# A change to a kernel

A Trainium2 kernel in raw Bass. Each change is traced through the code before it is run; then its result is given, and at the end why.

## The inputs

From the reference program:

~~~python
kernel_name = 'mk_adj_resnorm_d4_adj_r2_6e0825'
~~~

The reference program's inputs, by name, type and shape:

~~~text
x: float32 [8, 1024, 64]
adj: float32 [1024, 1024]
L0_gnn_H: float32 [1024, 64]
L0_gnn_W: float32 [64, 64]
L0_gnn_W_ind: float32 [64, 64]
L0_gnn_a_node: float32 [64]
L0_gnn_a_gn: float32 [64]
L0_gnn_a_ge: float32 [64]
L0_gnn_fcW: float32 [64, 128]
L0_gnn_fcb: float32 [128]
L0_gnn_av: float32 [128]
L1_gnn_Wh: float32 [8, 64, 128]
L1_gnn_bh: float32 [8, 128]
L1_gnn_W_out: float32 [1024, 64]
L1_gnn_b_out: float32 [64]
L2_gnn_intervention_value: float32 [1, 64]
L2_gnn_W1: float32 [64, 128]
L2_gnn_b1: float32 [64]
L2_gnn_W2: float32 [64, 64]
L2_gnn_b2: float32 [64]
L3_gnn_W: float32 [64, 64]
L3_gnn_a: float32 [128]
~~~

## The kernel

This version passes the check below. Parts that the changes do not touch are left out, as marked.

~~~python
from contextlib import ExitStack
import numpy as np
import concourse.bass as bass
from concourse import mybir
F32 = mybir.dt.float32
F16 = mybir.dt.float16
BF16 = mybir.dt.bfloat16
I32 = mybir.dt.int32
ACT = mybir.ActivationFunctionType
ALU = mybir.AluOpType
AX = mybir.AxisListType
P = 128
B, N, D = 8, 1024, 64
NT = N // P
HEADS, HID = 8, 128
E = 64
HALF = 512
NEG = -1.0e30
LOWEST = -3.0e38
SPLIT = 4096.0
# ... lines 21 to 24 left out
class Mem:
    def __init__(self, nc, ctx, tag=""):
        self.nc, self.ctx, self.tag, self.sems = nc, ctx, tag, []
    def sb(self, name, shape, dt=F32):
        return self.ctx.enter_context(self.nc.sbuf_tensor(self.tag + name, shape, dt))
    def ps(self, name, shape, dt=F32):
        return self.ctx.enter_context(self.nc.psum_tensor(self.tag + name, shape, dt))
    def sem(self, name):
        if not self.sems:
            self.ctx.callback(self.clear)
        self.sems.append(self.nc.alloc_semaphore(self.tag + name))
        return self.sems[-1]
# ... lines 37 to 39 left out
def cols(i, width=P):
    return slice(i * width, (i + 1) * width)
def apart(eng, c):
    eng.sem_inc(c["passed"], 1)
# ... lines 44 to 50 left out
            def _(pool):
                pool.memset(c["ident"][:, :], 0.0).then_inc(zeroed, 1)
                pool.wait_ge(zeroed, 1)
                pool.affine_select(out=c["ident"][:, :], in_=c["ident"][:, :], compare_op=ALU.not_equal, fill=1.0,
                                   base=0, pattern=[[-1, P]], channel_multiplier=1).then_inc(built, 1)
                pool.wait_ge(built, 1)
                pool.tensor_copy(c["ident16"][:, :], c["ident"][:, :]).then_inc(built, 1)
                pool.wait_ge(built, 2)
def load(nc, pairs, tag):
    with ExitStack() as ctx:
        loaded = Mem(nc, ctx).sem("loaded_" + tag)
        with nc.Block() as block:
            @block.sync
            def _(sp):
                for dst, src in pairs:
                    sp.dma_start(dst, src).then_inc(loaded, 16)
                sp.wait_ge(loaded, 16 * len(pairs))
def layer_norm(nc, X, tag, pairs=(), out=None):
    CH = 4
    with ExitStack() as ctx:
# ... lines 71 to 77 left out
        S = {k: m.sem("ln_" + k + tag) for k in ("sum", "mean", "centred", "centred_pool", "squared", "square_sum",
                                                 "var", "std", "rstd", "done", "done_pool", "stored")}
        loaded = m.sem("ln_loaded" + tag)
# ... lines 81 to 84 left out
        def rows(k, part):
            return x[:, k * G + part.start:k * G + part.stop, :]
        DVE, POOL = slice(0, GD), slice(GD, G)
        with nc.Block() as block:
# ... lines 89 to 103 left out
            def _(dve):
# ... lines 105 to 123 left out
                def scale(k):
# ... lines 125 to 138 left out
            def _(pool):
# ... lines 140 to 143 left out
                def scale(k):
# ... lines 145 to 154 left out
            def _(act):
                for k in range(CH + 1):
                    if k < CH:
                        act.wait_ge(S["centred"], k + 1)
                        act.wait_ge(S["centred_pool"], k + 1)
                        act.activation(sq[:, k, :, :], rows(k, slice(0, G)), ACT.Square).then_inc(S["squared"], 1)
                    if k:
                        act.wait_ge(S["var"], k)
                        act.activation(std[:, k - 1, :], var[:, k - 1, :], ACT.Sqrt).then_inc(S["std"], 1)
def l0_prepare(nc, w, X, st):
    LANES = 2
    with ExitStack() as ctx:
# ... lines 167 to 175 left out
        h_neg = m.sb("h_neg", [P, NT, E])
        avb = m.sb("avb", [P, P])
        def lanes(name, shape):
            return [m.sb(f"{name}{l}", shape) for l in range(LANES)]
# ... lines 180 to 187 left out
        he_ = lanes("he", [P, E])
# ... lines 189 to 191 left out
        psN_ = [m.ps(f"psN{l}", [P, N]) for l in range(LANES)]
        psP_ = [m.ps(f"psP{l}", [P, N]) for l in range(LANES)]
        def each_lane(eng, steps, ahead=()):
            def pair(b, last=False):
                for step in steps:
                    if step in ahead and last:
                        continue
                    for l in range(LANES):
                        step(b + l + (LANES if step in ahead else 0), l)
            for step in ahead:
                for l in range(LANES):
                    step(l, l)
            with eng.Fori(0, B // LANES - 1) as i:
                pair(LANES * i)
            pair(B - LANES, last=True)
        loaded = m.sem("l0_loaded")
        xb_loaded = [m.sem(f"l0_xb_loaded{l}") for l in range(LANES)]
        pro = {k: m.sem("l0_" + k) for k in ("avec", "L_ps", "masks", "avb")}
        S = {k: m.sem("l0_" + k) for k in (
# ... lines 211 to 214 left out
        c_stored = [m.sem(f"l0_c_stored{l}") for l in range(LANES)]
        with nc.Block() as block:
            @block.sync
            def _(sp):
                n = 0
                for dst, src in ((W2[:, 0:D], w["W0"]), (W2[:, D:2 * D], w["W0"]),
# ... lines 221 to 231 stand in the diff
                        .then_inc(xb_loaded[l], 16)
                def store_c(b, l):
                    sp.wait_ge(S["batch"], b + 1 + LANES)
                    sp.dma_start(st["crows"][bass.ds(E * b, E), :], cT_[l][:, :]).then_inc(c_stored[l], 16)
                each_lane(sp, [load_x, store_c], ahead=(load_x,))
                for l in range(LANES):
                    sp.wait_ge(c_stored[l], 16 + 16 * B // LANES)
# ... lines 239 to 245 stand in the diff
                dve.tensor_scalar(out=avec[:, 1, :], in0=ones[0:D, :], scalar1=wvec[:, 1:2], scalar2=None,
                                  op0=ALU.mult).then_inc(pro["avec"], 1)
                dve.tensor_scalar(out=avb[:, :], in0=ones[:, :], scalar1=st["av"][:, 0:1], scalar2=None,
                                  op0=ALU.mult).then_inc(pro["avb"], 1)
                dve.tensor_scalar(out=hT_neg[:, :], in0=hT_neg[:, :], scalar1=0.0, scalar2=NEG,
                                  op0=ALU.is_le, op1=ALU.mult).then_inc(pro["masks"], 1)
                dve.tensor_scalar(out=h_neg[:, :, :], in0=h_neg[:, :, :], scalar1=0.0, scalar2=NEG,
                                  op0=ALU.is_le, op1=ALU.mult).then_inc(pro["masks"], 1)
                dve.wait_ge(pro["L_ps"], 1)
                dve.tensor_copy(Lnode[:, :], psN_[0][0:D, 0:P]).then_inc(pro["masks"], 1)
                dve.tensor_copy(Lgate[:, :], psN_[0][0:D, P:2 * P]).then_inc(pro["masks"], 1)
# ... lines 257 to 275 left out
                def agg(b, l):
                    dve.wait_ge(S["agg_ps"], b + 1)
                    dve.tensor_copy(agT_[l][:, 0, :], psN_[l][:, HALF:HALF + E]).then_inc(S["agg"], 1)
                    dve.tensor_copy(agT_[l][:, 1, :], psN_[l][:, HALF:HALF + E]).then_inc(S["agg"], 1)
                    pairs = psN_[l][:, HALF:HALF + E].rearrange("p (j i) -> p j i", i=2)
                    dve.tensor_copy(st["aggP"][0:D, bass.ds(b, 1), :], pairs[0:D, :, 0].unsqueeze(1)).then_inc(S["agg"], 1)
                    dve.tensor_copy(st["aggP"][D:P, bass.ds(b, 1), :], pairs[D:P, :, 1].unsqueeze(1)).then_inc(S["agg"], 1)
                def edge_elu(b, l):
# ... lines 284 to 288 left out
                    dve.scalar_tensor_tensor(out=he_[l][:, :], in0=ex_[l][:, :], scalar=-1.0, in1=he_[l][:, :],
                                             op0=ALU.add, op1=ALU.min).then_inc(S["he"], 1)
# ... lines 291 to 371 left out
            def _(pe):
                pe.sem_inc(S["projected_g"], LANES)
                ident = st["ident"]
# ... lines 375 to 404 left out
                def alpha(b, l):
                    pe.wait_ge(S["alpha"], b + 1)
                    apart(pe, st)
                    for t in range(NT):
                        last = pe.transpose(psN_[l][:, cols(t, E)], al_[l][0:E, cols(t)], ident[0:E, 0:E])
                    last.then_inc(S["alphaT_ps"], 1)
                def agg(b, l):
                    pe.wait_ge(S["alphaT"], b + 1)
                    for t in range(NT):
                        last = pe.matmul(psN_[l][:, HALF:HALF + E], hN_[l][:, t, :], alT_[l][:, t, :],
                                         start=(t == 0), stop=(t == NT - 1))
                    last.then_inc(S["agg_ps"], 1)
# ... lines 417 to 423 stand in the diff
                    pe.matmul(psN_[l][:, 0:E], avb[:, :], Tse_[l][:, :], start=True, stop=True).then_inc(S["se_ps"], 1)
                def coefs(b, l):
                    pe.wait_ge(S["c_ready"], b + 1)
                    apart(pe, st)
                    for t in range(NT):
                        last = pe.transpose(psN_[l][0:E, cols(t)], alT_[l][:, t, :], ident[:, :])
                    last.then_inc(S["cT_ps"], 1)
                each_lane(pe, [project_nodes, project_gate, alpha, agg, edge, edge_score, project_ht, project_h, coefs],
                          ahead=(project_ht, project_h))
def l0_industry(nc, w, st, adjT, IND):
    PARTS = 4
    with ExitStack() as ctx:
# ... lines 436 to 453 left out
        psI = [m.ps(f"psI{i}", [P, B, D]) for i in range(4)]
        w_loaded, x_loaded = m.sem("ind_w_loaded"), [m.sem(f"ind_x_loaded{k}") for k in range(PARTS)]
        adj_loaded = [m.sem("adjrow_loaded0"), m.sem("adjrow_loaded1")]
        adjT_loaded = [m.sem(f"adjT_loaded{k}") for k in range(PARTS)]
        adj_cast, adj_stored = m.sem("adj_cast"), m.sem("adj_stored")
        S = {k: m.sem("ind_" + k) for k in ("ones", "y_ps", "y", "peak", "c_ps", "bound", "pow2", "unsc", "sc", "hi", "lo",
                                            "neg", "deg", "deg1", "rdeg", "back", "ps", "ready")}
        with nc.Block() as block:
            @block.sync
            def _(sp):
                sp.dma_start(Wi[:, :], w["Wind"]).then_inc(w_loaded, 16)
                for k in range(PARTS):
                    sp.dma_start(xT[:, cols(k, B // PARTS), :], w["xT"][:, cols(k, B // PARTS), :])\
                        .then_inc(x_loaded[k], 16)
# ... lines 468 to 479 left out
            def _(pool):
                pool.memset(ones[:, :], 1.0).then_inc(S["ones"], 1)
                for t in range(NT):
                    pool.wait_ge(adjT_loaded[t * PARTS // NT], 16)
                    pool.tensor_copy(adjH[:, t, :], adjT[:, t, :]).then_inc(adj_cast, 1)
            @block.vector
            def _(dve):
# ... lines 487 to 502 left out
                def low(b):
                    dve.wait_ge(S["hi"], b + 1)
                    dve.scalar_tensor_tensor(out=YL[:, :, b, :], in0=Y[:, :, b, :], scalar=sc[:, b:b + 1],
                                             in1=YH[:, :, b, :], op0=ALU.mult, op1=ALU.subtract).then_inc(S["lo"], 1)
                def degrees(t):
# ... lines 508 to 510 left out
                    dve.tensor_reduce(out=deg[:, t:t + 1], in_=adj[:, t % 2, :], axis=AX.X, op=ALU.add)\
# ... lines 512 to 517 left out
                    dve.reciprocal(rdeg[:, t:t + 1], deg[:, t:t + 1]).then_inc(S["rdeg"], 1)
                    dve.wait_ge(S["rdeg"], t + 1)
                    dve.tensor_scalar(out=back[:, t, :], in0=unsc[:, :], scalar1=rdeg[:, t:t + 1], scalar2=None,
                                      op0=ALU.mult).then_inc(S["back"], 1)
# ... lines 522 to 528 stand in the diff
                    find_peak(b)
                    if b:
                        find_scale(b - 1)
                        low(b - 1)
# ... lines 533 to 542 left out
            def _(pe):
# ... lines 544 to 551 left out
                for b in range(B):
                    if b % (B // PARTS) == 0:
                        pe.wait_ge(x_loaded[b * PARTS // B], 16)
# ... lines 555 to 564 left out
                for t in range(NT):
                    if t >= 4:
                        pe.wait_ge(S["ready"], t - 3)
                    for j in range(NT):
                        pe.matmul(psI[t % 4][:, :, :], adjH[:, j, cols(t)], YH[:, j, :, :], start=(j == 0), stop=False)
                        last = pe.matmul(psI[t % 4][:, :, :], adjH[:, j, cols(t)], YL[:, j, :, :],
                                         start=False, stop=(j == NT - 1))
                    last.then_inc(S["ps"], 1)
            @block.scalar
            def _(act):
                def high(b):
                    act.wait_ge(S["sc"], b + 1)
                    act.activation(YH[:, :, b, :], Y[:, :, b, :], ACT.Copy, scale=sc[:, b:b + 1]).then_inc(S["hi"], 1)
                for b in range(B):
                    act.wait_ge(S["y_ps"], b + 1)
                    act.activation(Y[:, :, b, :], psY[b % 2][:, :, :], ACT.Copy).then_inc(S["y"], 1)
# ... lines 581 to 587 stand in the diff
    with ExitStack() as ctx:
        m = Mem(nc, ctx)
        SEL = m.sb("SEL", [P, E, D], F16)
        SUM = m.sb("SUM", [P, D])
# ... lines 592 to 594 left out
        psB = m.ps("psB", [P, N])
        psX = [m.ps(f"psXe{i}", [P, N]) for i in range(2)]
        psA = m.ps("psA", [P, HALF])
        sel = m.sem("sel_step")
        c_loaded = [m.sem(f"edge_c_loaded{k}") for k in range(RING)]
        S = {k: m.sem("edge_" + k) for k in ("beta", "v", "relu", "exp", "elu", "y", "summed", "g")}
# ... lines 601 to 625 left out
        with nc.Block() as block:
# ... lines 627 to 641 left out
            def _(pool):
# ... lines 643 to 645 left out
                for k in range(2):
                    pool.affine_select(out=SEL[:, :, :], in_=SEL[:, :, :], compare_op=ALU.not_equal, fill=1.0 / SPLIT,
                                       base=-E * k, pattern=[[-1, E], [0, D]], channel_multiplier=1).then_inc(sel, 1)
# ... lines 649 to 651 left out
                def weigh(g, k, first=False):
                    pool.wait_ge(S["elu"], RING * g + k + 1)
                    pool.wait_ge(c_loaded[k], 32 * g + 32)
                    if not first:
                        pool.wait_ge(S["summed"], RING * (g - 1) + k + 1)
                    pool.tensor_tensor(out=y[:, k, :], in0=el[:, k, :], in1=cc[:, k, :], op=ALU.mult)\
                        .then_inc(S["y"], 1)
# ... lines 659 to 664 left out
            def _(pe):
                pe.wait_ge(sel, 6)
                def gates(b, g, k):
                    b, j = place(b, g, k)
                    for hf in range(2):
                        last = pe.matmul(psB[:, cols(hf, HALF)], SEL[:, bass.ds(2 * j, 2), :],
                                         st["BS"][:, b, cols(hf, HALF)], start=True, stop=True)
                    last.then_inc(S["beta"], 1)
                def add_up(b, g, k):
# ... lines 674 to 676 left out
                    for hf in range(2):
                        last = pe.matmul(psA[cols(hf, D), :], SUM[:, :], y[:, k % RING, cols(hf, HALF)],
                                         start=first, stop=final)
                    last.then_inc(S["summed"], 1)
                def step(b, g, k, s, last=False):
                    if not (last and k >= 1):
                        pe.wait_ge(S["v"], count(b, g, k + 2))
# ... lines 684 to 690 stand in the diff
                gates(0, 0, 1)
                pe.wait_ge(S["v"], 2)
                gates(0, 0, 2)
                phases(pe, step)
# ... lines 695 to 697 left out
            def _(dve):
                def gate(b, g, k):
                    dve.wait_ge(S["beta"], count(b, g, k))
                    b, j = place(b, g, k)
                    dve.scalar_tensor_tensor(out=v[:, k % RING, :], in0=st["hT"][:, b, :],
                                             scalar=st["aggP"][:, b, bass.ds(j, 1)], in1=psB[:, :],
                                             op0=ALU.subtract, op1=ALU.mult).then_inc(S["v"], 1)
                def elu(b, g, k):
                    dve.wait_ge(S["relu"], count(b, g, k))
                    dve.wait_ge(S["exp"], count(b, g, k))
                    dve.scalar_tensor_tensor(out=el[:, k, :], in0=psX[k % 2][:, :], scalar=-1.0, in1=el[:, k, :],
                                             op0=ALU.add, op1=ALU.min).then_inc(S["elu"], 1)
                def step(b, g, k, s, last=False):
                    elu(b, g, k)
                    if not (last and k >= 2):
                        gate(b, g, k + 2)
                gate(0, 0, 0)
                gate(0, 0, 1)
                phases(dve, step)
            @block.scalar
            def _(act):
                def exps(b, g, k, early=False, fresh=False):
# ... lines 720 to 723 left out
                    agg = st["aggP"][:, bb, bass.ds(j, 1)]
                    act.activation(el[:, k % RING, :], v[:, k % RING, :], ACT.Relu, bias=agg).then_inc(S["relu"], 1)
                    if not fresh:
                        act.wait_ge(S["elu"], count(b, g, k - 2))
                        apart(act, st)
                    act.activation(psX[k % 2][:, :], v[:, k % RING, :], ACT.Exp, bias=agg).then_inc(S["exp"], 1)
# ... lines 730 to 738 stand in the diff
                    if isinstance(g, int) and g == 0 and k == 2 and s == RING:
                        copy_sum(b - 1)
# ... lines 741 to 877 stand in the diff
SLOPE = 0.01
def l1_prepare(nc, w, c, X, st):
    with ExitStack() as ctx:
        m = Mem(nc, ctx)
# ... lines 882 to 886 left out
        psM = m.ps("psM", [P, HEADS, D])
        psW = m.ps("psW", [P, HEADS, D])
        psC = m.ps("psC", [P, D])
        psX = [m.ps(f"psX{i}", [P, N], F16) for i in range(2)]
        S = {k: m.sem("l1p_" + k) for k in ("x_hi", "x_lo", "m_ps", "m_abs", "m_max", "pow2", "inv", "scale", "ms",
                                            "m_hi", "m_lo", "mask", "bb", "w_ps", "lin", "xt_ps", "xt_act", "xt_dve")}
        XP, M12, tab = st["XP"], st["M12"], st["tab"]
        with nc.Block() as block:
            @block.vector
            def _(dve):
                dve.tensor_copy(bb[:, :, :], bh[:, :].unsqueeze(2).broadcast_to([P, HEADS, P])).then_inc(S["bb"], 1)
# ... lines 898 to 902 left out
                dve.scalar_tensor_tensor(out=xp[:, :, D:2 * D], in0=x, scalar=SPLIT, in1=xp[:, :, 0:D],
                                         op0=ALU.mult, op1=ALU.subtract).then_inc(S["x_lo"], 1)
                dve.wait_ge(S["m_abs"], 1)
                dve.tensor_reduce(out=top[:, 0, :], in_=Ms[:, :, :], axis=AX.X, op=ALU.max).then_inc(S["m_abs"], 1)
# ... lines 907 to 914 left out
                dve.tensor_scalar(out=tab[:, :, BIAS], in0=bh[:, :], scalar1=1.0 - SLOPE, scalar2=None, op0=ALU.mult)\
                    .then_inc(S["scale"], 1)
# ... lines 917 to 919 left out
                dve.tensor_scalar(out=tab[:, :, WLIN:WLIN + D], in0=psW[:, :, :], scalar1=SLOPE, scalar2=None,
                                  op0=ALU.mult).then_inc(S["scale"], 1)
# ... lines 922 to 942 left out
            def _(pool):
                pool.wait_ge(S["m_abs"], 2)
                pool.partition_all_reduce(top[:, 1, :], top[:, 0, :], P, bass.bass_isa.ReduceOp.max)\
                    .then_inc(S["m_max"], 1)
                pool.wait_ge(S["lin"], 1)
                pool.tensor_copy(st["H2"][:, :, :, :].rearrange("p t b f -> p (t b) f"),
                                 lin[:, :].unsqueeze(1).broadcast_to([P, NT * B, D])).then_inc(S["mask"], 1)
# ... lines 950 to 972 left out
            def _(act):
                act.wait_ge(S["m_ps"], 1)
                act.activation(Ms[:, :, :], psM[:, :, :], ACT.Abs).then_inc(S["m_abs"], 1)
                for b in range(B):
                    act.wait_ge(S["xt_ps"], b + 1)
                    act.activation(st["XT1"][D:P, b, :], psX[b % 2][0:D, :], ACT.Copy).then_inc(S["xt_act"], 1)
                    act.activation(st["XT1"][0:D, b, :], psX[b % 2][0:D, :], ACT.Copy).then_inc(S["xt_act"], 1)
def l1_heads(nc, c, st):
    U = B * HEADS
    RING = 4
    with ExitStack() as ctx:
# ... lines 984 to 1004 left out
        psA = m.ps("psAtt", [P, HALF])
        psY = m.ps("psY", [P, HALF])
        psR = m.ps("psR", [P, HALF])
        psG = m.ps("psG", [P, HALF])
        psG16 = psG[:, :].bitcast(F16)
        S = {k: m.sem("l1_" + k) for k in (
            "scales", "weights", "g_ps", "g_hi", "g_lo", "gt_ps", "gt", "scores", "masked", "bias", "exps", "hi", "lo",
            "o_ps", "rinv32", "rinv_hi", "rinv", "r_ps", "r_copied", "o_scaled", "y_ps", "y", "h2_ps", "h2")}
# ... lines 1013 to 1026 left out
        with nc.Block() as block:
            @block.sync
            def _(sp):
                def turn(u, t, first=False):
                    g, half, r = NT * u + t, t // 4, t % 4
                    if r == 0 and not (first and half == 0):
                        if not first:
                            sp.wait_ge(S["o_ps"], 2 * u + half - 1)
                            apart(sp, c)
                    sp.wait_ge(S["hi"], g + 1)
                    apart(sp, c)
                    sp.dma_start_transpose(EH[half][:, :, cols(r)], Hn[:, r, :]).then_inc(hi_turned[r], 16)
                    sp.wait_ge(S["lo"], g + 1)
                    apart(sp, c)
                    sp.dma_start_transpose(EL[half][:, :, cols(r)], Ln[:, r, :]).then_inc(lo_turned[r], 16)
                def unit(u, q, first=False, second=False, last=False):
                    for t in range(NT):
                        turn(u, t, first)
                phases(sp, unit)
# ... lines 1046 to 1072 left out
            def _(pe):
# ... lines 1074 to 1091 left out
                def turned(u, half, early=False):
# ... lines 1093 to 1176 left out
            def _(act):
# ... lines 1178 to 1189 left out
                def g_high(u):
                    act.wait_ge(S["g_ps"], u + 1)
                    act.activation(gg[:, :, 0:D], psG[:, :].rearrange("p (t f) -> p t f", f=D), ACT.Copy,
                                   scale=1.0 / SPLIT).then_inc(S["g_hi"], 1)
# ... lines 1194 to 1223 left out
            def _(dve):
# ... lines 1225 to 1233 left out
                def bias(u, q, t):
# ... lines 1235 to 1265 left out
                def scale(i, early=False):
# ... lines 1267 to 1316 left out
def l1_output(nc, c, X, H2, bout):
    with ExitStack() as ctx:
        m = Mem(nc, ctx, "out_")
        neg, ident = c["neg"], c["ident"]
# ... lines 1321 to 1325 left out
        with nc.Block() as block:
            absd, part_max, all_max, step = (m.sem(k) for k in ("absd", "part_max", "all_max", "scale_step"))
            @block.scalar
            def _(act):
                h = H2[:, :, :, :].rearrange("p (k t) b f -> p k (t b f)", k=4)
                for k in range(4):
                    act.activation(Z[:, k, :], h[:, k, :], ACT.Abs).then_inc(absd, 1)
            @block.gpsimd
            def _(pool):
                pool.wait_ge(part_max, 5)
                pool.partition_all_reduce(top[:, 1:2], top[:, 0:1], P, bass.bass_isa.ReduceOp.max).then_inc(all_max, 1)
# ... lines 1337 to 1376 left out
        psA = m.ps("psA", [P, HALF])
        psB = m.ps("psB", [P, HALF])
        psB16 = psB[:, :].bitcast(F16)
        S = {k: m.sem(k) for k in (
            "h_hi", "h_lo", "xt_ps", "xt", "xg", "scores", "masked", "bias", "exps", "transposed", "hi", "lo",
            "o_ps", "ot", "on_ps", "rinv", "o1", "o2", "o3", "x")}
# ... lines 1383 to 1388 left out
        with nc.Block() as block:
            @block.gpsimd
            def _(pool):
                def add_x(i, b, half):
                    pool.wait_ge(S["o3"], i + 1)
                    dst = X[:, 4 * half:4 * half + 4, b, :]
                    pool.tensor_tensor(out=dst, in0=dst, in1=o3[:, :, :], op=ALU.add).then_inc(S["x"], 1)
# ... lines 1396 to 1404 left out
            def _(pe):
                def turn(b, q):
                    pe.wait_ge(S["h_lo"], b + 1)
                    for t in range(NT):
                        last = pe.transpose(psB16[:, cols(t)], HP[q][:, t, :], c["ident16"][:, :])
                    last.then_inc(S["xt_ps"], 1)
# ... lines 1411 to 1484 left out
            def _(act):
# ... lines 1486 to 1488 left out
                def exps(b, q, t):
                    act.wait_ge(S["bias"], NT * b + t + 1)
                    act.activation(Z[:, t % 4, :], Z[:, t % 4, :], ACT.Exp, bias=nb[:, t % 4:t % 4 + 1],
                                   scale=sc[:, 2:3], accum_out=rs[q][:, t:t + 1]).then_inc(S["exps"], 1)
# ... lines 1493 to 1524 left out
            def _(dve):
# ... lines 1526 to 1545 left out
                def bias(b, t):
# ... lines 1547 to 1640 left out
def layer2(nc, w, c, X):
# ... lines 1642 to 1644 left out
    with ExitStack() as ctx:
# ... lines 1646 to 1663 left out
        S = {k: m.sem("l2_" + k) for k in (
            "zeroed", "copied", "started", "peak", "c_ps", "bound", "pow2", "unsc", "sc", "hi", "lo", "w_ps", "w12", "b12",
            "vt_ps", "vt", "eff_ps", "eff", "h_ps", "h", "v_ps", "v", "x")}
        def both(p):
            return slice(2 * p, 2 * p + 2)
        with nc.Block() as block:
            @block.gpsimd
            def _(pool):
                for n, k in enumerate((W1a, W1b, W2, W2n)):
                    pool.memset(k[0:D, D:P], 0.0).then_inc(S["zeroed"], 1)
                    pool.wait_ge(S["zeroed"], 2 * n + 1)
                    pool.memset(k[D:P, 0:D], 0.0).then_inc(S["zeroed"], 1)
                    pool.wait_ge(S["zeroed"], 2 * n + 2)
                pool.memset(ones[:, :], 1.0).then_inc(S["zeroed"], 1)
                pool.wait_ge(S["zeroed"], 9)
            @block.vector
            def _(dve):
# ... lines 1681 to 1716 left out
                def add_x(p):
                    dve.tensor_tensor(out=X[:, :, both(p), :], in0=X[:, :, both(p), :], in1=V[:, :, both(p), :],
                                      op=ALU.add).then_inc(S["x"], 1)
# ... lines 1720 to 1746 left out
            def _(pe):
                def turn(p):
                    pe.wait_ge(S["started"], p + 1)
                    if p >= 2:
                        pe.wait_ge(S["vt"], p - 1)
                    for t in range(NT):
                        last = pe.transpose((psH, psN)[p % 2][:, cols(t)],
                                            V[:, t, both(p), :].rearrange("p b f -> p (b f)"), c["ident"][:, :])
                    last.then_inc(S["vt_ps"], 1)
# ... lines 1756 to 1818 left out
            def _(act):
# ... lines 1820 to 1822 left out
                def high(n):
                    p = n % PAIRS
                    act.wait_ge(S["sc"], n + 1)
                    act.activation(VH[:, p, :, :].rearrange("p t (b f) -> p t b f", f=D), V[:, :, both(p), :], ACT.Copy,
                                   scale=sc[:, p:p + 1]).then_inc(S["hi"], 1)
# ... lines 1828 to 1854 left out
def l3_attention(nc, c, X, W3T, A):
    AHEAD = 5
    SLOPE = 0.2
    R = D + 1
    with ExitStack() as ctx:
        m = Mem(nc, ctx, "add_")
        neg, ident = c["neg"], c["ident"]
# ... lines 1862 to 1878 left out
        psA = m.ps("psO", [R, HALF])
        psV = m.ps("psV", [P, HALF])
        psN = psV[:, 0:4 * R].rearrange("p (t r) -> p t r", r=R)
        S = {k: m.sem("at_" + k) for k in (
            "ones", "t_ps", "t", "v_ps", "v", "e1_ps", "e1", "e2_ps", "masked", "na", "bias", "relu",
            "joined", "exps", "transposed", "ev0", "ev1", "o_ps", "ot", "on_ps", "rinv", "o1", "o2", "oexp", "o3", "x")}
# ... lines 1885 to 1893 left out
        def later(b, q, t, ahead, last=False):
            t = t + ahead
            return (b, q, t) if t < NT else None if last else (b + 1, 1 - q, t - NT)
        with nc.Block() as block:
            @block.sync
            def _(sp):
                def stage(b, q):
                    sp.dma_start(Xb[q][:, :, :], X[:, :, bass.ds(b, 1), :].squeeze(2)).then_inc(staged[q], 16)
                def unit(b, q, first=False, ending=False, last=False):
                    if not ending:
                        sp.wait_ge(S["t_ps"], 2 * b + 2)
                        apart(sp, c)
                        stage(b + 2, q)
                stage(0, 0)
                stage(1, 1)
                phases(sp, unit)
            @block.gpsimd
            def _(pool):
# ... lines 1912 to 1916 left out
                def add_x(b):
                    pool.wait_ge(S["o3"], b + 1)
                    pool.tensor_tensor(out=X[:, :, b, :], in0=X[:, :, b, :], in1=o2[:, :, :], op=ALU.add)\
                        .then_inc(S["x"], 1)
# ... lines 1921 to 1935 left out
            def _(pe):
# ... lines 1937 to 1958 left out
                def transpose(b, t, first=False):
                    g = NT * b + t
                    pe.wait_ge(S["exps"], g + 1)
                    for k in range(2):
                        if not (first and t == 0):
                            pe.wait_ge(S[f"ev{k}"], g)
                        for j in range(4):
                            end = pe.transpose(psE[k][:, cols(j)], Z[:, t, cols(4 * k + j)], ident[:, :])
                        end.then_inc(S["transposed"], 1)
# ... lines 1968 to 1981 left out
                def turn(i):
                    pe.wait_ge(S["ot"], i + 1)
                    for t in range(4):
                        last = pe.transpose(psN[:, t, :], OT[:, cols(t)], ident[0:R, 0:R])
                    last.then_inc(S["on_ps"], 1)
# ... lines 1987 to 2037 left out
            def _(act):
# ... lines 2039 to 2045 left out
                def rise(b, q, t, early=False):
# ... lines 2047 to 2050 left out
                    act.activation(up[:, t % 2, :], Z[:, t, :], ACT.Relu, bias=e1[q][:, t:t + 1],
                                   scale=(1.0 - SLOPE) / SLOPE).then_inc(S["relu"], 1)
# ... lines 2053 to 2087 left out
            def _(dve):
# ... lines 2089 to 2110 left out
                def bias(b, q, half, early=False):
# ... lines 2112 to 2187 left out
def layer3(nc, w, c, X):
    with ExitStack() as ctx:
# ... lines 2190 to 2193 left out
        with ExitStack() as inner:
            mi = Mem(nc, inner)
            psA = mi.ps("psA3", [D, 2, P])
# ... lines 2197 to 2199 left out
                def _(dve):
                    dve.memset(a3b[:, :, :], 1.0).then_inc(ones, 1)
                    dve.wait_ge(ones, 1)
                    for k in range(2):
                        dve.tensor_scalar(out=a3b[:, k, :], in0=a3b[:, k, :], scalar1=a3[:, k:k + 1], scalar2=None,
                                          op0=ALU.mult).then_inc(rep, 1)
                    dve.wait_ge(a_ps, 1)
                    for k in range(2):
                        dve.tensor_copy(A[k][:, :], psA[:, k, :]).then_inc(done, 1)
                @block.tensor
                def _(pe):
                    pe.wait_ge(rep, 2)
                    for k in range(2):
                        last = pe.matmul(psA[:, k, :], W3[:, :], a3b[:, k, :], start=True, stop=True)
                    last.then_inc(a_ps, 1)
# ... lines 2215 to 2217 left out
def build(nc, w, out, layers=(0, 1, 2, 3)):
    with ExitStack() as ctx:
        m = Mem(nc, ctx)
        X = m.sb("X", [P, NT, B, D])
        c = {"ident": m.sb("ident", [P, P]), "ident16": m.sb("ident16", [P, P], F16),
             "built": m.sem("ident_built"), "passed": m.sem("passed"),
             "neg": m.sb("neg", [P, NT, N], BF16)}
# ... lines 2225 to 2228 left out
        for last, n in zip(layers, layers[1:]):
# ... lines 2230 to 2234 left out
def host_layout(v):
    x, adj, H = v["x"], v["adj"], v["L0_gnn_H"]
# ... lines 2237 to 2242 left out
        "H": tiles(H).transpose(1, 0, 2),
# ... lines 2244 to 2271 left out
~~~

## The check

Each version is built for the chip and then run in the instruction-level simulator with its race detector on. The run must end, and the outputs must be finite and agree with the reference within bounds. A version can fail by a data race, a semaphore race, a deadlock, NaN or inf, wrong values, a read of memory that it has not written, or a refusal by the build. The simulator fills memory that was never written with NaN and refuses most reads of bytes that still belong to an earlier tile.

## Change 1, to the kernel above

~~~diff
--- before.py
+++ after.py
@@ -221,11 +221,11 @@
                                  (WT2[:, 0:D], w["W0T"]), (WT2[:, D:2 * D], w["W0T"]),
                                  (wvec[:, 0:1], w["a_node"]), (wvec[:, 1:2], w["a_gn"]), (wvec[:, 2:3], w["a_ge"]),
                                  (hT_neg[0:E, :], w["HT"]), (hT_neg[E:P, :], w["HT"]),
-                                 (h_neg[:, :, :], w["H"]), (st["fcW"][:, :], w["fcW"]), (st["fcb"][:, :], w["fcb"]),
+                                 (h_neg[:, :, :], w["H"]), (st["fcW"][0:D, :], w["fcW"]), (st["fcW"][D:P, :], w["fcW"]), (st["fcb"][:, :], w["fcb"]),
                                  (st["av"][:, 0:1], w["av"])):
                     sp.dma_start(dst, src).then_inc(loaded, 16)
                     n += 1
-                assert n == 13
+                assert n == 14
                 def load_x(b, l):
                     sp.wait_ge(S["projected_g"], b + 1)
                     sp.dma_start(xb_[l][:, :], w["xT"][:, bass.ds(b, 1), :].squeeze(1))\
@@ -239,7 +239,7 @@
             @block.vector
             def _(dve):
                 dve.memset(ones[:, :], 1.0).then_inc(pro["avb"], 1)
-                dve.wait_ge(loaded, 16 * 13)
+                dve.wait_ge(loaded, 16 * 14)
                 dve.wait_ge(pro["avb"], 1)
                 dve.tensor_scalar(out=avec[:, 0, :], in0=ones[0:D, :], scalar1=wvec[:, 0:1], scalar2=None,
                                   op0=ALU.mult).then_inc(pro["avec"], 1)
@@ -417,7 +417,7 @@
                 def edge(b, l):
                     pe.wait_ge(S["he"], b + 1)
                     pe.matmul(psN_[l][:, 0:1], agT_[l][0:D, :, :], wvec[:, 2:3], start=True, stop=True)
-                    pe.matmul(psN_[l][:, E:2 * E], st["fcW"][:, :], he_[l][0:D, :], start=True, stop=True)\
+                    pe.matmul(psN_[l][:, E:2 * E], st["fcW"][0:D, :], he_[l][0:D, :], start=True, stop=True)\
                         .then_inc(S["edge_ps"], 1)
                 def edge_score(b, l):
                     pe.wait_ge(S["Tse"], b + 1)
@@ -522,7 +522,7 @@
                 def leave(t):
                     dve.wait_ge(S["back"], t + 1)
                     dve.wait_ge(S["ps"], t + 1)
-                    dve.tensor_tensor(out=IND[:, t, :, :], in0=psI[t % 4][:, :, :],
+                    dve.tensor_tensor(out=IND[:, t % 4, :, t // 4, :], in0=psI[t % 4][:, :, :],
                                       in1=back[:, t, :].unsqueeze(2).broadcast_to([P, B, D]), op=ALU.mult)\
                         .then_inc(S["ready"], 1)
                 for b in range(B):
@@ -581,7 +581,7 @@
                     if b:
                         high(b - 1)
                 high(B - 1)
-def l0_edges(nc, st, gT, y):
+def l0_edges(nc, st, gP, y):
     J = E // 2
     RING = 4
     G = J // RING
@@ -684,7 +684,7 @@
                         gates(b, g, k + 3)
                     if s >= 3:
                         if isinstance(g, int) and g == 0 and k == 3 and s == RING:
-                            pe.wait_ge(S["g"], 2 * b)
+                            pe.wait_ge(S["g"], b)
                         add_up(b, g, k - 3)
                 gates(0, 0, 0)
                 pe.wait_ge(S["v"], 1)
@@ -730,9 +730,7 @@
                 def copy_sum(b):
                     act.wait_ge(S["summed"], J * b + J)
                     apart(act, st)
-                    for hf in range(2):
-                        act.activation(gT[:, bass.ds(b, 1), cols(hf, HALF)].squeeze(1), psA[cols(hf, D), :], ACT.Copy)\
-                            .then_inc(S["g"], 1)
+                    act.activation(gP[:, bass.ds(b, 1), :].squeeze(1), psA[:, :], ACT.Copy).then_inc(S["g"], 1)
                 def step(b, g, k, s, last=False):
                     if not (last and k == 3):
                         exps(b, g, k + 1, early=s < 3, fresh=s == 0)
@@ -741,137 +739,180 @@
                 exps(0, 0, 0, early=True, fresh=True)
                 phases(act, step)
                 copy_sum(B - 1)
-def l0_combine(nc, w, st, X, IND, gT):
-    LANES = 2
+def l0_combine(nc, w, st, X, IND, gP):
+    Q = NT // 2
     with ExitStack() as ctx:
         m = Mem(nc, ctx)
-        def lanes(name, shape):
-            return [m.sb(f"{name}{l}", shape) for l in range(LANES)]
-        indb = lanes("indb", [P, NT, D])
-        gb = lanes("gb", [D, N])
-        indT = lanes("indT", [D, N])
-        T1 = lanes("T1", [P, N])
-        T2 = lanes("T2", [P, N])
-        gN = lanes("gN", [P, NT, D])
-        d = lanes("dmix", [P, NT, D])
-        wt = lanes("wt", [P, NT])
-        psF = [m.ps(f"psF{l}", [P, N]) for l in range(LANES)]
-        psGn = [m.ps(f"psGn{l}", [P, NT, D]) for l in range(LANES)]
-        psD = [m.ps(f"psD{l}", [P, NT]) for l in range(LANES)]
-        S = {k: m.sem("comb_" + k) for k in ("ind", "g", "tr", "indT", "fc1", "fc2", "tanh1", "tanh2", "t", "diff", "w", "w1",
-                                             "gN", "d", "d2", "d3", "x")}
-        def each_lane(eng, steps):
-            with eng.Fori(0, B // LANES) as i:
-                for step in steps:
-                    for l in range(LANES):
-                        step(LANES * i + l, l)
+        def two(name, shape):
+            return [m.sb(f"{name}{q}", shape) for q in range(2)]
+        indT = two("indT", [P, HALF])
+        T1 = two("T1", [P, N])
+        T2 = two("T2", [P, N])
+        d = two("dmix", [P, NT, D])
+        wt = two("wt", [P, NT])
+        psT = m.ps("psT", [P, HALF])
+        psD = m.ps("psD", [P, HALF])
+        psG = [m.ps(f"psGn{q}", [P, HALF]) for q in range(2)]
+        psI = m.ps("psFi", [P, N])
+        psF = m.ps("psFg", [P, N])
+        S = {k: m.sem("comb_" + k) for k in ("turned_i", "turned_g", "indT", "fc1", "fc2", "tanh1", "tanh2", "t", "diff", "w", "w1",
+                                             "d", "d2", "d3", "x")}
         x_loaded = m.sem("comb_x_loaded")
+        def paired(v):
+            return v.rearrange("p (h t) f -> p t h f", t=Q)
+        def g_rows(b):
+            return psG[b % 2][:, :].rearrange("p (t h f) -> p t h f", h=2, f=D)
         with nc.Block() as block:
             @block.sync
             def _(sp):
                 sp.dma_start(X[:, :, :, :], w["x"]).then_inc(x_loaded, 16)
             @block.tensor
             def _(pe):
-                def fc(l, src):
-                    for hf in range(2):
-                        last = pe.matmul(psF[l][:, cols(hf, HALF)], st["fcW"][:, :], src[:, cols(hf, HALF)],
-                                         start=True, stop=True)
+                def turn_industry(b):
+                    if b:
+                        pe.wait_ge(S["indT"], b)
+                    for t in range(Q):
+                        last = pe.transpose(psT[:, cols(t)], IND[:, t, b, :, :].rearrange("p h f -> p (h f)"),
+                                            st["ident"][:, :])
+                    last.then_inc(S["turned_i"], 1)
+                def turn_g(b):
+                    if b >= 2:
+                        pe.wait_ge(S["d3"], b - 1)
+                    for t in range(Q):
+                        last = pe.transpose(psG[b % 2][:, cols(t)], gP[:, b, cols(t)], st["ident"][:, :])
+                    last.then_inc(S["turned_g"], 1)
+                def fc(ps, src):
+                    for h in range(2):
+                        rows = slice(D * h, D * h + D)
+                        last = pe.matmul(ps[:, cols(h, HALF)], st["fcW"][rows, :], src[rows, :], start=True, stop=True)
                     return last
-                def turn(b, l):
-                    pe.wait_ge(S["ind"], b + 1)
-                    pe.wait_ge(S["g"], b + 1)
-                    pe.wait_ge(S["tanh2"], b + 1)
-                    apart(pe, st)
-                    for t in range(NT):
-                        pe.transpose(psF[l][0:D, cols(t)], indb[l][:, t, :], st["ident"][:, :])
-                        last = pe.transpose(psGn[l][:, t, :], gb[l][:, cols(t)], st["ident"][0:D, 0:D])
-                    last.then_inc(S["tr"], 1)
-                def fc_industry(b, l):
+                def fc_industry(b):
                     pe.wait_ge(S["indT"], b + 1)
-                    fc(l, indT[l]).then_inc(S["fc1"], 1)
-                def fc_g(b, l):
-                    pe.wait_ge(S["tanh1"], b + 1)
-                    fc(l, gb[l]).then_inc(S["fc2"], 1)
-                def difference(b, l):
+                    if b:
+                        pe.wait_ge(S["tanh1"], b)
+                    fc(psI, indT[b % 2][:, :]).then_inc(S["fc1"], 1)
+                def fc_g(b):
+                    if b:
+                        pe.wait_ge(S["tanh2"], b)
+                    fc(psF, gP[:, b, :]).then_inc(S["fc2"], 1)
+                def difference(b):
+                    q = b % 2
                     pe.wait_ge(S["t"], b + 1)
-                    pe.wait_ge(S["w"], b + 1)
-                    for t in range(NT):
-                        last = pe.matmul(psD[l][:, t:t + 1], T1[l][:, cols(t)], st["av"][:, 0:1], start=True, stop=True)
+                    if b:
+                        pe.wait_ge(S["w"], b)
+                    for t in range(NT):
+                        last = pe.matmul(psD[:, t:t + 1], T1[q][:, cols(t)], st["av"][:, 0:1], start=True, stop=True)
                     last.then_inc(S["diff"], 1)
-                each_lane(pe, [turn, fc_industry, fc_g, difference])
+                turn_industry(0)
+                for b in range(B):
+                    if b + 1 < B:
+                        turn_industry(b + 1)
+                    fc_industry(b)
+                    fc_g(b)
+                    turn_g(b)
+                    if b:
+                        difference(b - 1)
+                difference(B - 1)
             @block.scalar
             def _(act):
-                act.sem_inc(S["tanh2"], LANES)
-                act.sem_inc(S["w"], LANES)
-                def stage_g(b, l):
-                    act.activation(gb[l][:, :], gT[:, b, :], ACT.Copy).then_inc(S["g"], 1)
-                def copy_industry(b, l):
-                    act.wait_ge(S["tr"], b + 1)
-                    act.activation(indT[l][:, :], psF[l][0:D, :], ACT.Copy).then_inc(S["indT"], 1)
-                def tanh_industry(b, l):
+                def tanh_industry(b):
                     act.wait_ge(S["fc1"], b + 1)
-                    act.activation(T1[l][:, :], psF[l][:, :], ACT.Tanh, bias=st["fcb"][:, 0:1]).then_inc(S["tanh1"], 1)
-                def tanh_g(b, l):
+                    if b >= 2:
+                        act.wait_ge(S["diff"], b - 1)
+                    act.activation(T1[b % 2][:, :], psI[:, :], ACT.Tanh, bias=st["fcb"][:, 0:1]).then_inc(S["tanh1"], 1)
+                def tanh_g(b):
                     act.wait_ge(S["fc2"], b + 1)
-                    act.activation(T2[l][:, :], psF[l][:, :], ACT.Tanh, bias=st["fcb"][:, 0:1]).then_inc(S["tanh2"], 1)
-                def weight(b, l):
+                    act.activation(T2[b % 2][:, :], psF[:, :], ACT.Tanh, bias=st["fcb"][:, 0:1]).then_inc(S["tanh2"], 1)
+                def weight(b):
                     act.wait_ge(S["diff"], b + 1)
-                    act.activation(wt[l][:, :], psD[l][:, :], ACT.Tanh, scale=0.5).then_inc(S["w"], 1)
-                each_lane(act, [stage_g, copy_industry, tanh_industry, tanh_g, weight])
+                    if b >= 2:
+                        act.wait_ge(S["d2"], b - 1)
+                    act.activation(wt[b % 2][:, :], psD[:, 0:NT], ACT.Tanh, scale=0.5).then_inc(S["w"], 1)
+                for b in range(B):
+                    tanh_industry(b)
+                    tanh_g(b)
+                    if b:
+                        weight(b - 1)
+                weight(B - 1)
+            @block.gpsimd
+            def _(pool):
+                def subtract_tanh(b):
+                    q = b % 2
+                    pool.wait_ge(S["tanh1"], b + 1)
+                    pool.wait_ge(S["tanh2"], b + 1)
+                    pool.tensor_tensor(out=T1[q][:, :], in0=T1[q][:, :], in1=T2[q][:, :], op=ALU.subtract)\
+                        .then_inc(S["t"], 1)
+                def add_x(b):
+                    if b == 0:
+                        pool.wait_ge(x_loaded, 16)
+                    pool.wait_ge(S["d3"], b + 1)
+                    pool.tensor_tensor(out=X[:, :, b, :], in0=X[:, :, b, :], in1=d[b % 2][:, :, :], op=ALU.add)\
+                        .then_inc(S["x"], 1)
+                for b in range(B):
+                    subtract_tanh(b)
+                    if b:
+                        add_x(b - 1)
+                add_x(B - 1)
             @block.vector
             def _(dve):
-                def stage_industry(b, l):
-                    dve.tensor_copy(indb[l][:, :, :], IND[:, :, b, :]).then_inc(S["ind"], 1)
-                def copy_g(b, l):
-                    dve.wait_ge(S["tr"], b + 1)
-                    dve.tensor_copy(gN[l][:, :, :], psGn[l][:, :, :]).then_inc(S["gN"], 1)
-                def subtract(b, l):
-                    dve.wait_ge(S["gN"], b + 1)
-                    dve.tensor_tensor(out=d[l][:, :, :], in0=indb[l][:, :, :], in1=gN[l][:, :, :], op=ALU.subtract)\
-                        .then_inc(S["d"], 1)
-                def subtract_tanh(b, l):
-                    dve.wait_ge(S["tanh2"], b + 1 + LANES)
-                    dve.tensor_tensor(out=T1[l][:, :], in0=T1[l][:, :], in1=T2[l][:, :], op=ALU.subtract)\
-                        .then_inc(S["t"], 1)
-                def to_sigmoid(b, l):
-                    dve.wait_ge(S["w"], b + 1 + LANES)
-                    dve.tensor_scalar(out=wt[l][:, :], in0=wt[l][:, :], scalar1=0.5, scalar2=0.5, op0=ALU.mult,
+                def copy_industry(b):
+                    dve.wait_ge(S["turned_i"], b + 1)
+                    if b >= 2:
+                        dve.wait_ge(S["fc1"], b - 1)
+                    dve.tensor_copy(indT[b % 2][:, :], psT[:, :]).then_inc(S["indT"], 1)
+                def subtract(b):
+                    dve.wait_ge(S["turned_g"], b + 1)
+                    if b >= 2:
+                        dve.wait_ge(S["x"], b - 1)
+                    dve.tensor_tensor(out=paired(d[b % 2][:, :, :]), in0=IND[:, :, b, :, :], in1=g_rows(b),
+                                      op=ALU.subtract).then_inc(S["d"], 1)
+                def to_sigmoid(b):
+                    dve.wait_ge(S["w"], b + 1)
+                    dve.tensor_scalar(out=wt[b % 2][:, :], in0=wt[b % 2][:, :], scalar1=0.5, scalar2=0.5, op0=ALU.mult,
                                       op1=ALU.add).then_inc(S["w1"], 1)
-                def weigh(b, l):
+                def weigh(b):
+                    q = b % 2
                     dve.wait_ge(S["w1"], b + 1)
-                    dve.tensor_tensor(out=d[l][:, :, :], in0=d[l][:, :, :],
-                                      in1=wt[l][:, :].unsqueeze(2).broadcast_to([P, NT, D]),
+                    dve.wait_ge(S["d"], b + 1)
+                    dve.tensor_tensor(out=d[q][:, :, :], in0=d[q][:, :, :],
+                                      in1=wt[q][:, :].unsqueeze(2).broadcast_to([P, NT, D]),
                                       op=ALU.mult).then_inc(S["d2"], 1)
-                def add_g(b, l):
+                def add_g(b):
+                    v = paired(d[b % 2][:, :, :])
                     dve.wait_ge(S["d2"], b + 1)
-                    dve.tensor_tensor(out=d[l][:, :, :], in0=d[l][:, :, :], in1=gN[l][:, :, :], op=ALU.add)\
-                        .then_inc(S["d3"], 1)
-                def add_x(b, l):
-                    dve.wait_ge(x_loaded, 16)
-                    dve.wait_ge(S["d3"], b + 1)
-                    dve.tensor_tensor(out=X[:, :, b, :], in0=X[:, :, b, :], in1=d[l][:, :, :], op=ALU.add)\
-                        .then_inc(S["x"], 1)
-                each_lane(dve, [stage_industry, copy_g, subtract, subtract_tanh, to_sigmoid, weigh, add_g, add_x])
+                    dve.tensor_tensor(out=v, in0=v, in1=g_rows(b), op=ALU.add).then_inc(S["d3"], 1)
+                copy_industry(0)
+                for b in range(B):
+                    if b + 1 < B:
+                        copy_industry(b + 1)
+                    subtract(b)
+                    if b:
+                        to_sigmoid(b - 1)
+                        weigh(b - 1)
+                        add_g(b - 1)
+                to_sigmoid(B - 1)
+                weigh(B - 1)
+                add_g(B - 1)
 def layer0(nc, w, c, X):
     with ExitStack() as ctx:
         m = Mem(nc, ctx)
-        IND = m.sb("IND", [P, NT, B, D])
+        IND = m.sb("IND", [P, NT // 2, B, 2, D])
         st = dict(c)
         with ExitStack() as inner:
             mi = Mem(nc, inner)
             adjT = mi.sb("adjT0", [P, NT, N])
             l0_industry(nc, w, st, adjT, IND)
-        st["fcW"] = m.sb("fcW", [D, P])
+        st["fcW"] = m.sb("fcW", [P, P])
         st["fcb"] = m.sb("fcb", [P, 1])
         st["av"] = m.sb("av", [P, 1])
-        gT = m.sb("gT", [D, B, N])
+        gP = m.sb("gP", [P, B, HALF])
         st["hT"] = m.sb("hT", [P, B, N])
         st["BS"] = m.sb("BS", [P, B, N], F16)
         st["crows"] = nc.dram_tensor("coef_rows", [B * E, N], F32).ap()
         st["aggP"] = m.sb("aggP", [P, B, E // 2])
         l0_prepare(nc, w, X, st)
-        l0_edges(nc, st, gT, X[:, :, :, :].rearrange("p (k t) b f -> p k (t b f)", k=4))
-        l0_combine(nc, w, st, X, IND, gT)
+        l0_edges(nc, st, gP, X[:, :, :, :].rearrange("p (k t) b f -> p k (t b f)", k=4))
+        l0_combine(nc, w, st, X, IND, gP)
 TAB = HID + 3 + 2 * D
 BIAS, SCALE_P, SCALE_N, WOUT = HID, HID + 1, HID + 2, HID + 3
 WLIN = WOUT + D
~~~

### Trace

1. Hunks in order.
- `l0_prepare` sp: `fcW` is loaded twice, into partitions 0:D and D:P; `n == 14`.
- dve: wait becomes `16 * 14`.
- `edge`: lhsT is `fcW[0:D]`.
- `leave`: writes `IND[:, t % 4, :, t // 4, :]`.
- `l0_edges`: the parameter is `gP`; pe waits `S["g"] >= b`; `copy_sum` does one activation and one increment.
- `l0_combine`: rewritten with static loops, a pool block, and tensors psT, psD, psGn0/1, psFi, psFg.
- `layer0`: IND [P,4,B,2,D], fcW [P,P], gP [P,B,512].

2. Load count. The tuples are W2 (2), WT2 (2), wvec (3), hT_neg (2), h_neg, fcW, fcb, av, giving 13; one extra gives 14. The printed wait `dve.wait_ge(loaded, 16 * 14)` takes the full sum, so every DMA has landed. Another wait on `loaded` in left-out lines cannot be seen. Both destinations are [64,128], the shape the old `[D, P]` fcW took from the same source.

3. `edge`: `st["fcW"][0:D, :]` and `he_[l][0:D, :]` both start at partition 0 with K=64. The operands match, and the bytes read are the first copy, the same values as before.

4. `leave`. t=0 writes IND[:,0,:,0,:], t=3 writes [3,..,0], t=4 writes [0,..,1], t=7 writes [3,..,1]. The eight writes cover all (4,2) slots once. Out shape is [P,8,64], equal to psI and the broadcast. IND is therefore fully written before combine.

5. `copy_sum`. Does the new count still protect psA? PE, before `add_up(b, 0, 0)`, waits g >= b. Copies 0..b-1 give exactly b increments. For b=1, ACT reaches `copy_sum(0)` at k=2, s=RING, after summed >= 32, and increments to 1. For b=7, seven copies give 7. The tail `copy_sum(B - 1)` gives 8. psA is one bank, [128,512], and the matmuls fill partitions 0:64 with nodes 0..511 and 64:128 with nodes 512..1023. One 128-partition read gives gP[(h f), b, node within half]. The copy follows both matmuls because the increment sits on the last, and the Trainium skill's tensor engine page says matmuls complete in program order.

6. PSUM in combine: psT 1 bank, psD 1, psG 2, psFi 2, psFg 2, which makes 8 of 8. It fits exactly, provided the earlier contexts have left; both the industry and edges PSUM belong to closed `ExitStack`s. SBUF: gP is 16 KiB per partition where gT reserved 32, and the combine buffers lose indb, gb and gN, so usage shrinks.

7. Layout. `turn_industry`: IND[:, t, b, :, :] flattened is (h f) over node p of tile 4h+t. The transpose gives psT[(h f), 128t+p], which is node 512h+128t+p, matching gP. `fc`: rows 64h:64h+64 of both operands, output columns 512h.. are nodes in order. Both operands start at 0 or at 64, which are legal row tiles. `turn_g`: psG[p, 128t + 64h + f]; `g_rows` splits (t h f) to [P,4,2,64]. `paired(d)` is d index 4h+t as [P,4,2,64]; `IND[:, :, b, :, :]` is [P,4,2,64]. Shapes agree. `weigh` uses d in natural tile order with wt[:, t] from T1 columns cols(t), the same node tile.

8. Row tiles 0 and 64 may overlap on the PE. Do they write one bank? h=0 writes the first bank of psI or psF, h=1 the second. The next `fc` uses the other tensor. Different banks, so the row-tile collision rule is not met.

9. Operand legality. `subtract` and `add_g` have one PSUM input, g_rows; the other is SBUF. Each has three free dimensions; the vector operand page names three 3-D patterns for this layout, and the partition is carried separately, so three free dimensions appear to fit. Pool's operands T1, T2, X, d are all SBUF. All SBUF inputs start at partition 0.

10. PE and psT/indT. `turn_industry(b)` waits indT >= b, so copy b-1 has read psT. b=1 waits 1; b=7 waits 7. `copy_industry(b)` waits turned_i >= b+1 and, for b>=2, fc1 >= b-1: fc_industry(b-2) is complete before indT[b%2] is rewritten. b=2 waits 1, b=7 waits 6.

11. psI: `fc_industry(b)` waits tanh1 >= b, so ACT has read batch b-1. psF: tanh2 >= b likewise. psG: `turn_g(b)` waits d3 >= b-1, so add_g(b-2), the last reader of that slot, is done. psD: `difference(b)` waits w >= b, so weight(b-1) has read it.

12. T1/T2. `tanh_industry(b)` waits diff >= b-1, so difference(b-2) has read T1. Does T2 need its own wait? diff b-1 follows t b-1, which follows the pool read of T2 in batch b-2; ACT passed that wait before `tanh_g(b)`. T2 is ordered. Pool waits tanh1 and tanh2 >= b+1, so neither tile is read early.

13. wt and d. `weight(b)` waits d2 >= b-1, so weigh(b-2) has read wt. Vector's own chain: `to_sigmoid` waits w, `weigh` waits w1 and d, `add_g` waits d2. Each same-engine read after write has a wait. `subtract(b)` waits x >= b-1, so add_x(b-2) has read d[b%2]. Pool waits `x_loaded` at b=0, before touching X; later batches follow in its queue.

14. Deadlock, by hand. PE: TI0, TI1, FCI0, FCG0, TG0, TI2, FCI1, FCG1, TG1, DIFF0, TI3, FCI2, FCG2, TG2. TI2 needs CI1, which DVE does before SUB0. TG1 has no wait, so DIFF0 needs only pool's t=1. DVE at b=1: CI2 (turned_i 3, fc1 1), SUB1 (turned_g 2), then SIG0, which needs ACT's weight(0) after diff 1; all available. TG2 needs d3 >= 1, given by add_g(0). SUB2 needs x >= 1: pool does subtract_tanh(1), then add_x(0) on d3 1. Middle trip b=4: TG4 needs d3 3, done by DVE in trip 3 after SUB3, which needs turned_g 4 and x 2; weight(2) needs diff 3 from PE trip 3, after TG3, and TG3 needs d3 2 from DVE trip 2. No cycle. Tail: DIFF7 needs t 8 and w 7, which ACT issues in its trip 7; add_x(7) follows d3 8.

15. Formula: d = ind - g, wt = 0.5*tanh(diff/2)+0.5, d*wt + g, added to X. It is the same as before. T1 minus T2 keeps its sign on pool. Both copies of fcW hold the same weights.

16. Names: psT, psD, psFi and psFg are new; whether names may repeat cannot be seen in the left-out lines. gT is gone at all printed uses.

17. Weighing. The riskiest new access is psG[b%2], held from `subtract` to `add_g` while PE turns later batches. `pe.wait_ge(S["d3"], b - 1)` closes it. The remaining doubts are the three-free-dimension operands, exact PSUM fill and unseen lines. The forecast is that the version will pass.

Verdict before the run: it passes the check (chance of passing: 88 in 100).

### Result

The version passed the check. It also gave the right result on a Trainium2 chip.

## Why change 1 passed

A near version deadlocked:

~~~text
DeadlockException: Deadlock detected!
simulate(): machine quiescent with 24 timeline(s) still parked — deadlock:
  core 0 I-2936: parked on SemWait { wait: SyncWait { sync_type: semaphore, id: 110, ant_name: Some("comb_w"), wait_mode: sem_ge_imm, wait_value: Some(1), wait_reg: None }, receive_overhead_ns: 29 }
  core 0 I-3123: parked on SemWait { wait: SyncWait { sync_type: semaphore, id: 104, ant_name: Some("comb_fc1"), wait_mode: sem_ge_imm, wait_value: Some(2), wait_reg: None }, receive_overhead_ns: 8 }
[cut]
~~~

From that version to this one:

~~~diff
--- before.py
+++ after.py
@@ -751,9 +751,10 @@
         d = two("dmix", [P, NT, D])
         wt = two("wt", [P, NT])
-        psT = [m.ps(f"psT{q}", [P, HALF]) for q in range(2)]
+        psT = m.ps("psT", [P, HALF])
+        psD = m.ps("psD", [P, HALF])
         psG = [m.ps(f"psGn{q}", [P, HALF]) for q in range(2)]
         psI = m.ps("psFi", [P, N])
         psF = m.ps("psFg", [P, N])
-        S = {k: m.sem("comb_" + k) for k in ("turned", "indT", "fc1", "fc2", "tanh1", "tanh2", "t", "diff", "w", "w1",
+        S = {k: m.sem("comb_" + k) for k in ("turned_i", "turned_g", "indT", "fc1", "fc2", "tanh1", "tanh2", "t", "diff", "w", "w1",
                                              "d", "d2", "d3", "x")}
         x_loaded = m.sem("comb_x_loaded")
@@ -768,16 +769,17 @@
             @block.tensor
             def _(pe):
-                def turn(b):
-                    q = b % 2
-                    if b >= 2:
-                        pe.wait_ge(S["w"], b - 1)
+                def turn_industry(b):
+                    if b:
+                        pe.wait_ge(S["indT"], b)
                     for t in range(Q):
-                        pe.transpose(psT[q][:, cols(t)], IND[:, t, b, :, :].rearrange("p h f -> p (h f)"),
-                                     st["ident"][:, :])
+                        last = pe.transpose(psT[:, cols(t)], IND[:, t, b, :, :].rearrange("p h f -> p (h f)"),
+                                            st["ident"][:, :])
+                    last.then_inc(S["turned_i"], 1)
+                def turn_g(b):
                     if b >= 2:
                         pe.wait_ge(S["d3"], b - 1)
                     for t in range(Q):
-                        last = pe.transpose(psG[q][:, cols(t)], gP[:, b, cols(t)], st["ident"][:, :])
-                    last.then_inc(S["turned"], 1)
+                        last = pe.transpose(psG[b % 2][:, cols(t)], gP[:, b, cols(t)], st["ident"][:, :])
+                    last.then_inc(S["turned_g"], 1)
                 def fc(ps, src):
                     for h in range(2):
@@ -797,13 +799,16 @@
                     q = b % 2
                     pe.wait_ge(S["t"], b + 1)
-                    for t in range(NT):
-                        last = pe.matmul(psT[q][:, t:t + 1], T1[q][:, cols(t)], st["av"][:, 0:1], start=True, stop=True)
+                    if b:
+                        pe.wait_ge(S["w"], b)
+                    for t in range(NT):
+                        last = pe.matmul(psD[:, t:t + 1], T1[q][:, cols(t)], st["av"][:, 0:1], start=True, stop=True)
                     last.then_inc(S["diff"], 1)
-                turn(0)
+                turn_industry(0)
                 for b in range(B):
                     if b + 1 < B:
-                        turn(b + 1)
+                        turn_industry(b + 1)
                     fc_industry(b)
                     fc_g(b)
+                    turn_g(b)
                     if b:
                         difference(b - 1)
@@ -823,5 +828,5 @@
                     if b >= 2:
                         act.wait_ge(S["d2"], b - 1)
-                    act.activation(wt[b % 2][:, :], psT[b % 2][:, 0:NT], ACT.Tanh, scale=0.5).then_inc(S["w"], 1)
+                    act.activation(wt[b % 2][:, :], psD[:, 0:NT], ACT.Tanh, scale=0.5).then_inc(S["w"], 1)
                 for b in range(B):
                     tanh_industry(b)
@@ -852,9 +857,10 @@
             def _(dve):
                 def copy_industry(b):
-                    dve.wait_ge(S["turned"], b + 1)
+                    dve.wait_ge(S["turned_i"], b + 1)
                     if b >= 2:
                         dve.wait_ge(S["fc1"], b - 1)
-                    dve.tensor_copy(indT[b % 2][:, :], psT[b % 2][:, :]).then_inc(S["indT"], 1)
+                    dve.tensor_copy(indT[b % 2][:, :], psT[:, :]).then_inc(S["indT"], 1)
                 def subtract(b):
+                    dve.wait_ge(S["turned_g"], b + 1)
                     if b >= 2:
                         dve.wait_ge(S["x"], b - 1)
~~~

The place most easily broken is PE's own order. Before `difference(b - 1)`, PE already turns a later batch, so no wait ahead of it may depend on that `difference`.

In the near version psT held both the turned industry rows and the `difference` result. In trip b=1, `turn(2)` therefore waited `pe.wait_ge(S["w"], b - 1)`, that is w >= 1. Only `weight(0)` raises w to 1, after diff >= 1, and `difference(0)` stood behind `turn(2)` on the same queue. I-2936, parked on `comb_w` >= 1, is likely that PE wait. I-3123, on `comb_fc1` >= 2, is likely ACT in `tanh_industry(1)`, since `fc_industry(1)` is also behind `turn(2)`. The d3 >= 1 wait in `turn(2)` would have closed the same cycle.

Here psD is separate, and `turn_industry(2)` waits only `pe.wait_ge(S["indT"], b)`, value 2, given by `copy_industry(1)` in DVE trip 0. `turn_g` now comes after both `fc` calls. `turn_g(2)` needs d3 >= 1 from `add_g(0)`, and `difference(0)` was issued one PE trip earlier. `difference(b)` waits w >= b, which rests on the previous `difference`. The rule is in the code: a queue cannot pass a wait that only its own later instruction satisfies.

The trace in hindsight. The forecast was right. Step 14 decided it: the unrolled PE order puts DIFF0 before TG2, and TI2, which stands before DIFF0, needs only CI1. In the near version DVE also did CI1 before SUB0, but `turn(2)` waited on w and d3, which needed the later DIFF0. Step 17 ranked the psG hold as riskiest, closed by d3 >= b-1; the near run points at the issue order instead, which step 14 had covered. Step 9 rested on a guess that three free dimensions fit, and steps 2 and 16 on left-out lines; the pass and the chip run settle these for this version. The eight banks of step 6 recount to 1+1+2+2+2.

To carry over. When a software-pipelined kernel turns a later batch ahead of an earlier batch's last matmul on one queue, trace each slot-reuse wait to its increment and check that none depends on an instruction issued behind it on that queue.
